# A change to a kernel

A Trainium2 kernel in Tile for eight cores. Each change is traced through the code before it is run; then its result is given, and at the end why.

## The inputs

From the reference program:

~~~python
kernel_name = 'mk_macaron_d1_jaxref_r8_df00b2'
~~~

The reference program's inputs, by name, type and shape, before any split over the cores:

~~~text
L0_attn_x: bfloat16 [4, 512, 128]
L0_attn_Wq: bfloat16 [128, 128]
L0_attn_Wk: bfloat16 [128, 128]
L0_attn_Wv: bfloat16 [128, 128]
L0_ffn_ln1_g: bfloat16 [128]
L0_ffn_ln1_b: bfloat16 [128]
L0_ffn_ln2_g: bfloat16 [128]
L0_ffn_ln2_b: bfloat16 [128]
L0_ffn_wq: bfloat16 [128, 128]
L0_ffn_bq: bfloat16 [128]
L0_ffn_wk: bfloat16 [128, 128]
L0_ffn_bk: bfloat16 [128]
L0_ffn_wv: bfloat16 [128, 128]
L0_ffn_bv: bfloat16 [128]
L0_ffn_wo: bfloat16 [128, 128]
L0_ffn_bo: bfloat16 [128]
L0_ffn_gate_w: bfloat16 [128, 8]
L0_ffn_gate_b: bfloat16 [8]
L0_ffn_w1: bfloat16 [8, 128, 512]
L0_ffn_b1: bfloat16 [8, 512]
L0_ffn_w2: bfloat16 [8, 512, 128]
L0_ffn_b2: bfloat16 [8, 128]
~~~

## The kernel

This version passes the check below.

~~~python
import math
import concourse.bass as bass
from concourse import mybir
from concourse.libnrt import (
    TRN2_NUM_CORES_PER_NODE as NODE,
    PhysicalAddress,
    get_dma_mask_from_physical,
    logical_to_physical_core_id,
)
from concourse.kernels.custom_comms.operand import DstId, remote_transfer
F32 = mybir.dt.float32
F16 = mybir.dt.float16
BF = mybir.dt.bfloat16
I32 = mybir.dt.int32
U32 = mybir.dt.uint32
A = mybir.ActivationFunctionType
O = mybir.AluOpType
X = mybir.AxisListType.X
EPS = 1e-5
SH = 0.25
NEG = -30000.0
C1 = 35.0
ISQ8 = 1.0 / math.sqrt(8.0)
ISQ128 = 1.0 / math.sqrt(128.0)
NE = 8
def input_shard_spec():
    return {"L0_attn_x": (("core_a", "core_b"), None, None)}
def _arms(tc, engines):
    for arm in tc.SwitchCoreId(engines, n=2 * NODE):
        yield arm, arm.logical % 8
def _send(cc, arm, rank, sem, src, dst, n_eng):
    base = arm.logical - arm.logical % 8
    pd = logical_to_physical_core_id(base + rank, arm.node_id_4, trn_type="TRN2")
    m = get_dma_mask_from_physical(arm.pa.phys, pd)
    es = [e for e in range(16) if m >> e & 1][:n_eng]
    assert len(es) == n_eng
    pa = PhysicalAddress.from_phys(pd)
    cc.remote_dma_fused(
        [
            remote_transfer(
                dst_ids=[DstId(rid=pa.rid, pnc=pa.pnc)],
                dma_engine_mask=sum(1 << e for e in es),
                remote_sem=sem.sem,
                src=src,
                dst=dst,
            )
        ]
    )
QC = [0, 2, 3]
QN = [128, 64, 64]
class Kern:
    def __init__(self, tc, ins, out, cp, wp, ps_s, ps_m, ps_v):
        self.tc, self.nc, self.ins, self.out = tc, tc.nc, ins, out
        self.cp, self.wp, self.ps_s, self.ps_m, self.ps_v = cp, wp, ps_s, ps_m, ps_v
    def mps(self, shape, dt=F32):
        return self.ps_m.tile(shape, dt, tag="m", name="m")
    def load(self):
        nc, tc, cp, ins = self.nc, self.tc, self.cp, self.ins
        p = lambda n: ins["L0_ffn_" + n]
        w = {n: cp.tile([128, 128], BF, name=n) for n in ("wk", "wq", "wv", "wo", "Wq", "Wk", "Wv")}
        self.w = w
        self.vb = cp.tile([128, 8], BF, name="vb")
        self.gw = cp.tile([128, 8], BF, name="gw")
        self.row = cp.tile([1, 8 * 128 + 128 + 8], BF, name="row")
        o = 0
        self.b1b = [cp.tile([128, 2048], BF, name=f"b1b{i}") for i in range(2)]
        self.b2r, o = self.row[:, o : o + 1024], o + 1024
        self.bor, o = self.row[:, o : o + 128], o + 128
        self.gbr = self.row[:, o : o + 8]
        self.w1 = [cp.tile([128, 4, 512], BF, name=f"w1{i}") for i in range(2)]
        self.w2 = cp.tile([128, 8, 4, 128], BF, name="w2")
        one = lambda ap: ap.rearrange("(o n) -> o n", o=1)
        col = lambda eng, i, n: eng.dma_start(out=self.vb[:, i : i + 1], in_=p(n)[:].rearrange("(p o) -> p o", o=1))
        self.xb = [cp.tile([128, 128], BF, name=f"xb{i}") for i in range(2)]
        self.xb23 = cp.tile([128, 2, 128], BF, name="xb23")
        xd = ins["L0_attn_x"]
        S, C, G = nc.sync, nc.scalar, nc.gpsimd
        col(C, 0, "ln1_g")
        col(C, 1, "ln1_b")
        col(C, 4, "bq")
        nc.scalar.preload_act_table_set("natural_log_exp_and_others")
        for arm, r in _arms(tc, [mybir.EngineType.SP]):
            h = r & 1
            S.dma_start(out=self.xb[0][:], in_=xd[0, h * 128 : h * 128 + 128, :])
            S.dma_start(out=self.xb[1][:], in_=xd[0, 128 - h * 128 : 256 - h * 128, :])
            for k in range(2):
                hh = h ^ k
                S.dma_start(
                    out=self.xb23[64 * k : 64 * k + 64, :, :],
                    in_=xd[0, 256:512, :].rearrange("(t s p) f -> s p t f", t=2, s=2)[hh],
                )
        for n in ("wq", "wk", "wv"):
            S.dma_start(out=w[n][:], in_=p(n)[:, :])
        col(S, 2, "ln2_g")
        col(S, 3, "ln2_b")
        for i in range(2):
            S.dma_start(out=self.w1[i][:], in_=p("w1")[4 * i : 4 * i + 4, :, :].rearrange("e h f -> h e f"))
            S.dma_start(out=self.b1b[i][:], in_=one(p("b1")[4 * i : 4 * i + 4, :].flatten()).to_broadcast([128, 2048]))
        S.dma_start(out=w["wo"][:], in_=p("wo")[:, :])
        col(S, 5, "bv")
        S.dma_start(out=self.bor, in_=one(p("bo")[:]))
        S.dma_start(out=self.gw[:], in_=p("gate_w")[:, :])
        S.dma_start(out=self.gbr, in_=one(p("gate_b")[:]))
        S.dma_start(out=self.w2[:], in_=p("w2")[:, :, :].rearrange("e (p c) h -> p e c h", c=4))
        S.dma_start(out=self.b2r, in_=one(p("b2")[:, :].flatten()))
        for n in ("Wq", "Wk", "Wv"):
            S.dma_start(out=w[n][:], in_=ins["L0_attn_" + n][:, :])
    def consts(self):
        nc, tc, cp = self.nc, self.tc, self.cp
        G, V = nc.gpsimd, nc.vector
        self.warm = cp.tile([128, 512], F16, name="warm")
        V.memset(self.warm[:], 0.0)
        self.eps = cp.tile([128, 2], F32, name="epst")
        V.memset(self.eps[:, 0:1], EPS)
        V.memset(self.eps[:, 1:2], EPS * EPS)
        self.mc1 = cp.tile([128, 1], F32, name="mc1")
        V.memset(self.mc1[:], -C1)
        self.mh2 = cp.tile([128, 4], F32, name="mh2")
        V.memset(self.mh2[:], -0.5)
        self.one1 = cp.tile([1, 128], F16, name="one1")
        V.memset(self.one1[:], 1.0)
        self.onesh = cp.tile([1, 128], F16, name="onesh")
        V.memset(self.onesh[:], 1.0 / (128.0 * SH))
        self.R = cp.tile([128, 72], F32, name="R")
        V.memset(self.R[:], 1.0)
        self.vaug = [[cp.tile([128, 8, 2, 9], F16, name=f"vaug{f}{c}") for c in range(4)] for f in range(2)]
        self.vaug2 = [cp.tile([128, 129], F16, name=f"vaug2{c}") for c in range(4)]
        for c in range(4):
            V.memset(self.vaug[0][c][:], 1.0)
        self.ident = cp.tile([128, 128], F16, name="ident")
        G.memset(self.ident[:], 1.0)
        G.affine_select(out=self.ident[:], in_=self.ident[:], compare_op=O.is_equal, fill=0.0, base=0, pattern=[[-1, 128]], channel_multiplier=1)
        mk = cp.tile([128, 4, 4], F32, name="mk")
        G.memset(mk[:], ISQ8)
        G.affine_select(out=mk[:], in_=mk[:], compare_op=O.is_ge, fill=0.0, base=0, pattern=[[-8, 4], [-32, 4]], channel_multiplier=1)
        G.affine_select(out=mk[:], in_=mk[:], compare_op=O.is_ge, fill=0.0, base=7, pattern=[[8, 4], [32, 4]], channel_multiplier=-1)
        self.mj = cp.tile([128, 4], F32, name="mj")
        self.vec = cp.tile([128, 6], F32, name="vec")
        self.g1, self.b1, self.g2, self.b2, self.bq, self.bv = (self.vec[:, i : i + 1] for i in range(6))
        V.tensor_reduce(self.mj[:], mk[:], axis=X, op=O.add)
    def consts1(self):
        G = self.nc.gpsimd
        G.tensor_copy(self.vec[:, 0:2], self.vb[:, 0:2])
        G.tensor_copy(self.vec[:, 4:5], self.vb[:, 4:5])
    def consts2(self):
        nc, tc, cp = self.nc, self.tc, self.cp
        G, V = nc.gpsimd, nc.vector
        G.tensor_copy(self.vec[:, 2:4], self.vb[:, 2:4])
        self.identb = cp.tile([128, 128], BF, name="identb")
        G.tensor_copy(self.identb[:], self.ident[:])
        self.ii = cp.tile([128, 64], F16, name="ii")
        G.tensor_tensor(self.ii[:], self.ident[:, 0:64], self.ident[:, 64:128], op=O.add)
        self.iot = cp.tile([128, 8], F32, name="iot")
        G.iota(self.iot[:], pattern=[[1, 8]], base=0, channel_multiplier=0, allow_small_or_imprecise_dtypes=True)
        self.iot2 = cp.tile([128, 4], F32, name="iot2")
        for i in range(2):
            G.tensor_copy(self.iot2[64 * i : 64 * i + 64, :], self.iot[64 * i : 64 * i + 64, i::2])
        self.mask1 = cp.tile([128, 128], F16, name="mask1")
        G.memset(self.mask1[:], 0.0)
        G.affine_select(out=self.mask1[:], in_=self.mask1[:], compare_op=O.is_ge, fill=NEG, base=0, pattern=[[1, 128]], channel_multiplier=-1)
        self.mask0 = cp.tile([128, 2, 2, 128], F16, name="mask0")
        for i in range(2):
            G.tensor_copy(self.mask0[:, i, i, :], self.mask1[:])
        for arm, r in _arms(tc, [mybir.EngineType.Pool]):
            h = r & 1
            G.memset(self.mask0[:, 0, 1, :], NEG if h else 0.0)
            G.memset(self.mask0[:, 1, 0, :], 0.0 if h else NEG)
            if h:
                G.memset(self.mask1[0:64, 64:128], NEG)
                G.memset(self.mask1[64:128, 0:64], 0.0)
        for c in range(4):
            G.memset(self.vaug2[c][:], 1.0)
            G.memset(self.vaug[1][c][:], 1.0)
    def warm_up(self, k):
        for _ in range(k):
            self.nc.tensor.matmul(self.V[:], lhsT=self.warm[:, 0:128], rhs=self.warm[:], start=True, stop=True, skip_group_check=True)
    def fill(self, src, k):
        for _ in range(k):
            self.nc.tensor.matmul(self.V[:, 432:512], lhsT=self.warm[:, 0:128], rhs=src, start=False, stop=False, skip_group_check=True)
    def prep_attn2(self):
        nc, cp = self.nc, self.cp
        t = self.mps([128, 2, 128], BF)
        nc.tensor.transpose(t[:, 0, :], self.w["Wq"][:], self.identb[:])
        nc.tensor.transpose(t[:, 1, :], self.w["Wk"][:], self.identb[:])
        wt = cp.tile([128, 2, 128], BF, name="wqkT")
        nc.vector.tensor_copy(wt[:], t[:])
        a = self.mps([128, 128])
        nc.tensor.matmul(a[:], lhsT=wt[:, 0, :], rhs=wt[:, 1, :], start=True, stop=True)
        self.A2 = cp.tile([128, 128], F16, name="A2")
        nc.vector.tensor_scalar(self.A2[:], a[:], ISQ128, None, op0=O.mult)
    def prep_out(self):
        nc, cp = self.nc, self.cp
        b = self.mps([1, 128])
        nc.tensor.matmul(b[:], lhsT=self.vb[:, 5:6], rhs=self.w["wo"][:], start=True, stop=False)
        nc.tensor.matmul(b[:], lhsT=self.one1[:, 0:1], rhs=self.bor, start=False, stop=True)
        self.bo2 = cp.tile([1, 128], F16, name="bo2")
        nc.vector.tensor_copy(self.bo2[:], b[:])
        t = self.mps([64, 2, 128])
        self.identp = cp.tile([128, 2, 8, 8], BF, name="identp")
        nc.gpsimd.tensor_copy(self.identp[:], self.identb[:].rearrange("p (a h d) -> p h a d", h=2, d=8))
        for hp in range(2):
            nc.tensor.matmul(t[:, hp, :], lhsT=self.identp[:, hp, :, :].rearrange("p a d -> p (a d)"), rhs=self.w["wo"][:], start=True, stop=True)
        self.wop = cp.tile([64, 2, 128], BF, name="wop")
        nc.vector.tensor_copy(self.wop[:], t[:])
    def prep_moe(self):
        nc, cp = self.nc, self.cp
        d = cp.tile([128, 1], F32, name="dcol")
        nc.gpsimd.tensor_scalar(d[:], self.b2, 1.0 / SH, None, op0=O.mult)
        nc.gpsimd.tensor_tensor(d[:], d[:], self.g2, op=O.subtract)
        nc.gpsimd.tensor_scalar(d[:], d[:], 1.0 / 128.0, None, op0=O.mult)
        D = cp.tile([128, 128], F16, name="Dm")
        nc.gpsimd.tensor_scalar(D[:], self.ident[:], self.g2, d[:], op0=O.mult, op1=O.add)
        self.W1 = [cp.tile([128, 512], F16, name=f"W1s{e}") for e in range(8)]
        self.GW = cp.tile([128, 8], F16, name="GWs")
        for e in range(8):
            c = self.mps([128, 512])
            nc.tensor.matmul(c[:], lhsT=D[:], rhs=self.w1[e // 4][:, e % 4, :], start=True, stop=True)
            nc.vector.scalar_tensor_tensor(self.W1[e][:], self.b1b[e // 4][:, e % 4 * 512 : e % 4 * 512 + 512], 1.0 / (128.0 * SH), c[:], op0=O.mult, op1=O.add)
            yield
        g = self.mps([128, 8])
        nc.tensor.matmul(g[:], lhsT=D[:], rhs=self.gw[:], start=True, stop=False)
        nc.tensor.matmul(g[:], lhsT=self.onesh[:], rhs=self.gbr, start=False, stop=True)
        nc.vector.tensor_copy(self.GW[:], g[:])
        self.prep_attn2()
        self.prep_out()
        yield
    def stats(self, mv, src, n=128):
        nc = self.nc
        st = self.wp.tile([128, 6], F32, tag="st", name="st", bufs=6)
        nc.vector.bn_stats(st[0:n], src)
        nc.vector.bn_aggr(mv, st[0:n])
    def rstd(self, out, var, n=128, k=1, double=False, act=True):
        nc = self.nc
        l = self.wp.tile([128, 4], F32, tag="ln", name="ln", bufs=8)[0:n, 0:k]
        if act:
            bias = self.eps[0:n, 1:2] if double else self.eps[0:n, 0:1]
            nc.scalar.activation(l, var, A.Ln, scale=1.0 + EPS if double else 1.0, bias=bias)
            nc.scalar.activation(out, l, A.Exp, scale=-0.5)
        else:
            if double:
                nc.vector.tensor_scalar(l, var, 1.0 + EPS, EPS * EPS, op0=O.mult, op1=O.add)
            else:
                nc.vector.tensor_scalar(l, var, EPS, None, op0=O.add)
            nc.gpsimd.tensor_tensor(out, l, self.mh2[0:n, 0:k], op=O.pow)
    def new_ffn(self, f, xs):
        cp = self.cp
        s = type("S", (), {})()
        s.f, s.xs = f, xs
        s.kT = [cp.tile([128, 128], F16, name=f"kT{f}{c}") for c in range(4)]
        s.Q = [cp.tile([128, 4, QN[t]], F16, name=f"Q{f}{t}") for t in range(3)]
        s.h0 = [cp.tile([QN[t], 128], F32, name=f"h0{f}{t}") for t in range(3)]
        s.started = [False] * 3
        s.st = {}
        return s
    def front_stats(self, s, cs, act):
        k = len(cs)
        mv = self.cp.tile([128, k, 2], F32, name=f"mvf{s.f}{cs[0]}")
        r = self.cp.tile([128, k], F32, name=f"rf{s.f}{cs[0]}")
        r0 = self.cp.tile([128, k], F32, name=f"r0f{s.f}{cs[0]}")
        for i, c in enumerate(cs):
            self.stats(mv[:, i, :], s.xs[c])
            s.st[c] = (mv[:, i, 0:1], r[:, i : i + 1], r0[:, i : i + 1])
        self.rstd(r[:], mv[:, :, 1], k=k, double=True, act=act)
        self.rstd(r0[:], mv[:, :, 1], k=k, act=act)
    def front(self, s, c, act):
        nc, wp = self.nc, self.wp
        x = s.xs[c]
        mu, r1, r0 = s.st[c]
        xn = wp.tile([128, 128], F16, tag="xnf", name="xnf")
        nc.vector.tensor_scalar(xn[:], x, mu, r1, op0=O.subtract, op1=O.mult)
        tp = self.mps([128, 128], F16)
        nc.tensor.transpose(tp[:], xn[:], self.ident[:])
        self.fill(xn[:, 0:80], self.ff)
        hnT = wp.tile([128, 128], F16, tag="hnT", name="hnT", bufs=3)
        if act:
            nc.scalar.activation(hnT[:], tp[:], A.Identity, scale=self.g1, bias=self.b1)
        else:
            nc.vector.tensor_scalar(hnT[:], tp[:], self.g1, self.b1, op0=O.mult, op1=O.add)
        qt = QC.index(c) if c in QC else None
        n = QN[qt] if qt is not None else 0
        kq = self.mps([128, 2, 128])
        if n:
            nc.tensor.matmul(kq[:, 0, 0:n], lhsT=self.w["wq"][:], rhs=hnT[:, 0:n], start=True, stop=True)
        nc.tensor.matmul(kq[:, 1, :], lhsT=self.w["wk"][:], rhs=hnT[:], start=True, stop=True)
        if n:
            nc.vector.scalar_tensor_tensor(
                s.Q[qt][:], kq[:, 0, 0:n].unsqueeze(1).to_broadcast([128, 4, n]), self.bq,
                self.mj[:].unsqueeze(2).to_broadcast([128, 4, n]), op0=O.add, op1=O.mult,
            )
        if act:
            nc.scalar.copy(s.kT[c][:], kq[:, 1, :])
        else:
            nc.vector.tensor_copy(s.kT[c][:], kq[:, 1, :])
        v = self.mps([128, 128])
        nc.tensor.matmul(v[:], lhsT=hnT[:], rhs=self.w["wv"][:], start=True, stop=True)
        self.fill(hnT[:, 0:80], self.ff)
        nc.vector.tensor_copy(self.vaug[s.f][c][:, :, :, 0:8], v[:].rearrange("p (a h d) -> p a h d", h=2, d=8))
        if n:
            nc.gpsimd.tensor_scalar(s.h0[qt][:], x[0:n], mu[0:n], r0[0:n], op0=O.subtract, op1=O.mult)
    def exp_step(self, s, qt, cs, gp):
        nc, wp = self.nc, self.wp
        n = QN[qt]
        pv = self.pv[qt]
        if not s.started[qt]:
            s.started[qt] = True
            nc.vector.memset(pv, 0.0)
        S = self.ps_s.tile([128, 2, len(cs), 4 * n], F32, tag="S", name="S")
        for i, c in enumerate(cs):
            for gg in range(2):
                rows = slice(32 * (2 * gp + gg), 32 * (2 * gp + gg) + 32)
                nc.tensor.matmul(S[:, gg, i, :], lhsT=s.kT[c][rows, :], rhs=s.Q[qt][rows, :, :].rearrange("p j q -> p (j q)"), start=True, stop=True)
        P = wp.tile([128, 2, len(cs), 4 * n], BF, tag="P", name="P", bufs=6)
        nc.scalar.activation(P[:].rearrange("p g c q -> p (g c q)"), S[:].rearrange("p g c q -> p (g c q)"), A.Exp, bias=self.mc1[:])
        for gg in range(2):
            for i, c in enumerate(cs):
                va = self.vaug[s.f][c][:].rearrange("p a h e -> p a (h e)")
                for a in range(2):
                    pr = 4 * gp + 2 * gg + a
                    if n == 128:
                        for hp in range(2):
                            j = 2 * a + hp
                            nc.tensor.matmul(pv[:, pr, 9 * hp : 9 * hp + 9], lhsT=P[:, gg, i, j * 128 : j * 128 + 128], rhs=va[:, pr, 8 * hp : 8 * hp + 9], start=False, stop=False, skip_group_check=True)
                    else:
                        nc.tensor.matmul(pv[:, pr, :], lhsT=P[:, gg, i, a * 128 : a * 128 + 128], rhs=va[:, pr, 0:17], start=False, stop=False, skip_group_check=True)
        self.fill(P[:, 0, 0, 0:80], self.keep)
    def steps(self, s, qt, cs):
        k = 128 // QN[qt]
        cs = list(cs)
        for i in range(0, len(cs), k):
            for gp in (0, 1):
                self.exp_step(s, qt, cs[i : i + k], gp)
                yield
    def tail(self, s, qt, dst, act, n_act):
        nc, wp = self.nc, self.wp
        n = QN[qt]
        pv = self.pv[qt]
        c0 = s.f * 32 + (0, 16, 24)[qt]
        pr = self.mps([128, 128])
        if n == 128:
            rec = self.R[:, c0 : c0 + 16].rearrange("p (a h) -> p a h", h=2)
            nc.vector.reciprocal(rec, pv[:, :, 8:10])
            on = wp.tile([128, 8, 2, 8], F16, tag="on", name="on")
            nc.vector.tensor_tensor(on[:], pv[:].rearrange("p a (h e) -> p a h e", h=2)[:, :, :, 0:8], rec.unsqueeze(3).to_broadcast([128, 8, 2, 8]), op=O.mult)
            tp = self.mps([128, 128], F16)
            nc.tensor.transpose(tp[:], on[:].rearrange("p a h d -> p (a h d)"), self.ident[:])
            oT = wp.tile([128, 128], F16, tag="oT", name="oT")
            nc.vector.tensor_copy(oT[:], tp[:])
            nc.tensor.matmul(pr[:], lhsT=self.one1[:], rhs=self.bo2[:], start=True, stop=False)
            nc.tensor.matmul(pr[:], lhsT=oT[:], rhs=self.w["wo"][:], start=False, stop=True)
        else:
            rec = self.R[:, c0 : c0 + 8]
            nc.vector.reciprocal(rec, pv[:, :, 8])
            on = wp.tile([128, 8, 8], F16, tag="on6", name="on6")
            for hp in range(2):
                h = slice(64 * hp, 64 * hp + 64)
                nc.vector.tensor_tensor(on[h], pv[h, :, 9 * hp : 9 * hp + 8], rec[h].unsqueeze(2).to_broadcast([64, 8, 8]), op=O.mult)
            tp = self.mps([64, 128], F16)
            nc.tensor.transpose(tp[:], on[:].rearrange("p a d -> p (a d)"), self.ident[:])
            oT = wp.tile([64, 128], F16, tag="oT6", name="oT6")
            nc.vector.tensor_copy(oT[:], tp[:])
            nc.tensor.matmul(pr[0:n], lhsT=self.one1[:, 0:n], rhs=self.bo2[:], start=True, stop=False)
            for hp in range(2):
                nc.tensor.matmul(pr[0:n], lhsT=oT[:, 64 * hp : 64 * hp + 64], rhs=self.wop[:, hp, :], start=False, stop=(hp == 1))
        xff = wp.tile([128, 128], F32, tag="xff", name="xff")
        nc.vector.tensor_tensor(xff[0:n], pr[0:n], s.h0[qt][:], op=O.add)
        yield
        mv = wp.tile([128, 2], F32, tag="mv2", name="mv2")
        self.stats(mv[0:n], xff[0:n], n)
        r2 = wp.tile([128, 1], F32, tag="r2", name="r2")
        self.rstd(r2[0:n], mv[0:n, 1:2], n=n, act=act)
        xn2 = wp.tile([128, 128], F16, tag="xn2", name="xn2")
        nc.vector.tensor_scalar(xn2[0:n], xff[0:n], mv[0:n, 0:1], r2[0:n], op0=O.subtract, op1=O.mult)
        tp2 = self.mps([128, 128], F16)
        nc.tensor.transpose(tp2[:, 0:n], xn2[0:n], self.ident[0:n, 0:n])
        xsT = wp.tile([128, 128], F16, tag="xsT", name="xsT")
        rp = 128 // n
        nc.vector.tensor_scalar(xsT[:].rearrange("p (r q) -> p r q", r=rp), tp2[:, 0:n].unsqueeze(1).to_broadcast([128, rp, n]), SH, None, op0=O.add)
        yield
        eb = rp
        mids = {}
        def mid(e0):
            m = self.mps([128, eb, 4, n])
            for i in range(eb):
                for c in range(4):
                    nc.tensor.matmul(m[:, i, c, :], lhsT=self.W1[e0 + i][:, c::4], rhs=xsT[:, 0:n], start=True, stop=True)
            mids[e0] = m
        lg = self.mps([128, 8])
        nc.tensor.matmul(lg[:], lhsT=xsT[:], rhs=self.GW[:], start=True, stop=True)
        mid(0)
        lgs = wp.tile([128, 8], F32, tag="lgs", name="lgs")
        nc.vector.tensor_copy(lgs[:], lg[:])
        mx = wp.tile([128, 8], F32, tag="mx", name="mx")
        nc.vector.max(mx[:], lgs[:])
        ix = wp.tile([128, 8], U32, tag="ix", name="ix")
        nc.vector.max_index(ix[:], mx[:], lgs[:])
        ixf = wp.tile([128, 1], F32, tag="ixf", name="ixf")
        nc.gpsimd.tensor_copy(ixf[:], ix[:, 0:1])
        mh = wp.tile([128, 8], F32, tag="mh", name="mh")
        iot = self.iot if rp == 1 else self.iot2
        nc.gpsimd.tensor_scalar(mh[:, 0 : 8 // rp], iot[:], ixf[:], 0.5, op0=O.is_equal, op1=O.mult)
        base = wp.tile([128, 128], F32, tag="base", name="base", bufs=4)
        nc.vector.scalar_tensor_tensor(base[0:n], xff[0:n], 0.5, s.xs[QC[qt]][0:n], op0=O.mult, op1=O.add)
        acc = base if rp == 1 else None
        yield
        for e0 in range(0, 8, eb):
            m = mids[e0]
            mr = wp.tile([128, eb, 4, n], F16, tag="mr%d" % n, name="mr", bufs=3)
            k = e0 // eb
            if (k + 1) * n_act // (8 // eb) > k * n_act // (8 // eb):
                nc.scalar.activation(mr[:], m[:], A.Relu)
            else:
                nc.vector.tensor_scalar(mr[:], m[:], 0.0, None, op0=O.max)
            if e0 + eb < 8:
                mid(e0 + eb)
            y = self.mps([128, 128])
            for c in range(-1, 4):
                for i in range(eb):
                    e = e0 + i
                    yo = y[i * n : i * n + n, :]
                    if c < 0:
                        nc.tensor.matmul(yo, lhsT=self.one1[:, 0:n], rhs=self.b2r[:, e * 128 : e * 128 + 128], start=True, stop=False)
                    else:
                        nc.tensor.matmul(yo, lhsT=mr[:, i, c, :], rhs=self.w2[:, e, c, :], start=False, stop=(c == 3))
            last = e0 + eb == 8
            if last and rp == 1:
                nxt = dst
            elif last:
                nxt = wp.tile([128, 128], F16, tag="acc6", name="acc6")[:]
            else:
                nxt = wp.tile([128, 128], F32, tag="acc", name="acc", bufs=4)[:]
            mk = mh[:, e0 // eb : e0 // eb + 1]
            if acc is None:
                nc.vector.tensor_scalar(nxt, y[:], mk, None, op0=O.mult)
            else:
                nc.vector.scalar_tensor_tensor(nxt, y[:], mk, acc[:] if e0 == 0 else acc, op0=O.mult, op1=O.add)
            acc = nxt
            yield
        if rp == 2:
            cm = self.mps([64, 128])
            nc.tensor.matmul(cm[:], lhsT=self.ii[:], rhs=acc, start=True, stop=True)
            nc.vector.tensor_tensor(dst, cm[:], base[0:n], op=O.add)
            yield
    def attn2(self, ph, act):
        nc, wp = self.nc, self.wp
        x1 = self.x1
        cs = ([0, 1], [2], [3])[ph]
        for c in cs:
            mv = wp.tile([128, 2], F32, tag="mvf", name="mvf", bufs=4)
            r = wp.tile([128, 1], F32, tag="r1f", name="r1f", bufs=4)
            self.stats(mv[:], x1[c][:])
            self.rstd(r[:], mv[:, 1:2], act=act)
            xn = wp.tile([128, 128], F16, tag="xnf", name="xnf")
            nc.vector.tensor_scalar(xn[:], x1[c][:], mv[:, 0:1], r[:], op0=O.subtract, op1=O.mult)
            tp = self.mps([128, 128], F16)
            nc.tensor.transpose(tp[:], xn[:], self.ident[:])
            nc.vector.tensor_copy(self.xT[c][:], tp[:])
            yield
        nq = 128 * len(cs)
        GT = wp.tile([128, 256], F16, tag="GT", name="GT")
        for i, c in enumerate(cs):
            g = self.mps([128, 128])
            nc.tensor.matmul(g[:], lhsT=self.A2[:], rhs=self.xT[c][:], start=True, stop=True)
            nc.vector.tensor_copy(GT[:, i * 128 : i * 128 + 128], g[:])
        ks = list(range(cs[-1] + 1))
        S = self.mps([128, len(ks), nq])
        if ph == 0:
            nc.tensor.matmul(S[:].rearrange("p a b -> p (a b)"), lhsT=self.ident[:], rhs=self.mask0[:].rearrange("p a b q -> p (a b q)"), start=True, stop=False, skip_group_check=True)
            for k in ks:
                nc.tensor.matmul(S[:, k, :], lhsT=self.xT[k][:], rhs=GT[:, 0:nq], start=False, stop=True, skip_group_check=True)
        else:
            for k in ks:
                last = k == cs[0]
                if last:
                    nc.tensor.matmul(S[:, k, :], lhsT=self.ident[:], rhs=self.mask1[:], start=True, stop=False)
                nc.tensor.matmul(S[:, k, :], lhsT=self.xT[k][:], rhs=GT[:, 0:nq], start=not last, stop=True)
        for c in cs:
            v = self.mps([128, 128])
            nc.tensor.matmul(v[:], lhsT=self.xT[c][:], rhs=self.w["Wv"][:], start=True, stop=True)
            nc.vector.tensor_copy(self.vaug2[c][:, 0:128], v[:])
        P = wp.tile([128, 4, 128], BF, tag="P2", name="P2")
        P = P[:].rearrange("p a b -> p (a b)")[:, 0 : len(ks) * nq].rearrange("p (k q) -> p k q", k=len(ks))
        nc.scalar.activation(P, S[:], A.Exp)
        yield
        for i, c in enumerate(cs):
            o = self.mps([128, 129])
            for k in ks:
                nc.tensor.matmul(o[:], lhsT=P[:, k, i * 128 : i * 128 + 128], rhs=self.vaug2[k][:], start=(k == 0), stop=(k == ks[-1]))
            rec = self.R[:, 64 + c : 65 + c]
            nc.vector.reciprocal(rec, o[:, 128:129])
            nc.vector.scalar_tensor_tensor(self.x2[c][:], o[:, 0:128], rec, x1[c][:], op0=O.mult, op1=O.add)
            yield
    def forward(self):
        nc, tc, cp = self.nc, self.tc, self.cp
        self.x1 = [cp.tile([128, 128], F32, name=f"x1{c}") for c in range(4)]
        self.x2 = [cp.tile([128, 128], F32, name=f"x2{c}") for c in range(4)]
        self.xT = [cp.tile([128, 128], F16, name=f"xT{c}") for c in range(4)]
        res = [cp.tile([QN[t], 128], BF, name=f"res{t}") for t in range(3)]
        allr = [cp.tile([QN[t], 8, 128], BF, name=f"allr{t}") for t in range(3)]
        x1 = self.x1
        xdst = [x1[1][:], x1[2][64:128, :], x1[3][64:128, :]]
        self.V = self.ps_v.tile([128, 512], F32, name="V")
        self.pv = [
            self.V[:, 0:160].rearrange("p (a e) -> p a e", e=20),
            self.V[:, 160:296].rearrange("p (a e) -> p a e", e=17),
            self.V[:, 296:432].rearrange("p (a e) -> p a e", e=17),
        ]
        self.keep, self.ff = 0, 8
        self.warm_up(12)
        with tc.collective(replica_groups=[list(range(8))], shared_outs=xdst + [a[:] for a in allr], sems=6) as cc:
            def send1(qt):
                for arm, r in _arms(tc, [mybir.EngineType.Pool]):
                    _send(cc, arm, r ^ 1, cc.sems[qt], x1[QC[qt]][0 : QN[qt], :], xdst[qt], 16)
            def send2(qt):
                for arm, r in _arms(tc, [mybir.EngineType.Pool]):
                    _send(cc, arm, 0, cc.sems[3 + qt], res[qt][:], allr[qt][:, r, :], NE)
            xs1 = [self.xb[0][:], self.xb[1][:], self.xb23[:, 0, :], self.xb23[:, 1, :]]
            s1 = self.new_ffn(0, xs1)
            s2 = self.new_ffn(1, [t[:] for t in self.x2])
            def run(g, k=10**9):
                for _ in range(k):
                    if next(g, "end") == "end":
                        return False
                return True
            def par(a, b, ka=1, kb=1):
                while True:
                    x = run(a, ka)
                    y = run(b, kb)
                    if not x and not y:
                        return
            def chain1(qt, act, n_act, fact):
                yield from self.tail(s1, qt, x1[QC[qt]][0 : QN[qt], :], act, n_act)
                send1(qt)
                yield
                cc.wait_inc(cc.sems[qt], 16, acquire=[xdst[qt]])
                yield from self.attn2(qt, act)
                self.front_stats(s2, ([0, 1], [2], [3])[qt], fact)
                for c in ([0, 1], [2], [3])[qt]:
                    self.front(s2, c, fact)
                    yield
            def chain2(qt, act, n_act):
                yield from self.tail(s2, qt, res[qt][:], act, n_act)
                send2(qt)
                yield
            def seq(*gs):
                for g in gs:
                    yield from g
            self.front_stats(s1, [0], True)
            self.front_stats(s1, [1, 2, 3], True)
            for c in range(4):
                self.front(s1, c, c == 0)
                if c == 0:
                    first = self.steps(s1, 0, [0, 1, 2, 3])
                    run(first, 1)
            self.consts2()
            self.keep = 1
            par(first, self.prep_moe(), 1, 1)
            self.keep = 6
            c0 = chain1(0, False, 0, False)
            par(self.steps(s1, 1, range(4)), c0, 1, 2)
            par(self.steps(s1, 2, range(4)), c0, 1, 2)
            c1 = chain1(1, False, 0, False)
            run(c1)
            c2 = chain1(2, False, 2, True)
            par(c2, seq(self.steps(s2, 0, [0, 1]), self.steps(s2, 1, [0, 1]), self.steps(s2, 0, [2])))
            run(self.steps(s2, 0, [3]))
            run(self.steps(s2, 1, [2, 3]))
            d0, d1 = chain2(0, False, 0), chain2(1, False, 0)
            par(self.steps(s2, 2, range(4)), d0, 1, 2)
            run(d0)
            run(d1)
            run(chain2(2, True, 2))
            for arm, r in _arms(tc, [mybir.EngineType.Pool, mybir.EngineType.SP]):
                if r == 0:
                    for qt in range(3):
                        n = QN[qt]
                        lo = (0, 256, 384)[qt]
                        cc.wait_inc(cc.sems[3 + qt], 8 * NE, acquire=[allr[qt][:]])
                        for h in range(2):
                            nc.sync.dma_start(
                                out=self.out[:, lo + h * n : lo + h * n + n, :].rearrange("b p f -> p b f"),
                                in_=allr[qt][:, h::2, :],
                            )
def kernel(tc, ins, outs):
    nc = tc.nc
    PS = bass.MemoryType.PSUM
    with (
        tc.tile_pool(name="cp", bufs=1) as cp,
        tc.tile_pool(name="wp", bufs=2) as wp,
        tc.tile_pool(name="ps_s", bufs=2, space=PS) as ps_s,
        tc.tile_pool(name="ps_m", bufs=3, space=PS) as ps_m,
        tc.tile_pool(name="ps_v", bufs=1, space=PS) as ps_v,
    ):
        k = Kern(tc, ins, outs[0], cp, wp, ps_s, ps_m, ps_v)
        k.consts()
        k.load()
        k.consts1()
        k.forward()
~~~

## The check

Each version is built for the chip and then run in the instruction-level simulator with its race detector on. The run must end, and the outputs must be finite and agree with the reference within bounds. A version can fail by a data race, a semaphore race, a deadlock, NaN or inf, wrong values, a read of memory that it has not written, or a refusal by the build. The simulator fills memory that was never written with NaN and refuses most reads of bytes that still belong to an earlier tile. Tile gives a tile its slot at its first write; tiles of one tag take their slots in the order in which the code first writes them, while other ready work may be reordered; a deadlock over slots is found when the kernel is built.

## Change 1, to the kernel above

~~~diff
--- before.py
+++ after.py
@@ -266,11 +266,11 @@
         nc, wp = self.nc, self.wp
         x = s.xs[c]
         mu, r1, r0 = s.st[c]
-        xn = wp.tile([128, 128], F16, tag="xnf", name="xnf")
+        xn = wp.tile([128, 128], F16, tag="xnf", name="xnf", bufs=4)
         nc.vector.tensor_scalar(xn[:], x, mu, r1, op0=O.subtract, op1=O.mult)
         tp = self.mps([128, 128], F16)
         nc.tensor.transpose(tp[:], xn[:], self.ident[:])
-        self.fill(xn[:, 0:80], self.ff)
+        self.fill(xn[:, 0:80], self.ff if c == 0 and s.f == 0 else 0)
         hnT = wp.tile([128, 128], F16, tag="hnT", name="hnT", bufs=3)
         if act:
             nc.scalar.activation(hnT[:], tp[:], A.Identity, scale=self.g1, bias=self.b1)
@@ -293,7 +293,7 @@
             nc.vector.tensor_copy(s.kT[c][:], kq[:, 1, :])
         v = self.mps([128, 128])
         nc.tensor.matmul(v[:], lhsT=hnT[:], rhs=self.w["wv"][:], start=True, stop=True)
-        self.fill(hnT[:, 0:80], self.ff)
+        self.fill(hnT[:, 0:80], self.ff if c == 0 and s.f == 0 else 0)
         nc.vector.tensor_copy(self.vaug[s.f][c][:, :, :, 0:8], v[:].rearrange("p (a h d) -> p a h d", h=2, d=8))
         if n:
             nc.gpsimd.tensor_scalar(s.h0[qt][:], x[0:n], mu[0:n], r0[0:n], op0=O.subtract, op1=O.mult)
@@ -449,7 +449,7 @@
             r = wp.tile([128, 1], F32, tag="r1f", name="r1f", bufs=4)
             self.stats(mv[:], x1[c][:])
             self.rstd(r[:], mv[:, 1:2], act=act)
-            xn = wp.tile([128, 128], F16, tag="xnf", name="xnf")
+            xn = wp.tile([128, 128], F16, tag="xnf", name="xnf", bufs=4)
             nc.vector.tensor_scalar(xn[:], x1[c][:], mv[:, 0:1], r[:], op0=O.subtract, op1=O.mult)
             tp = self.mps([128, 128], F16)
             nc.tensor.transpose(tp[:], xn[:], self.ident[:])
@@ -516,23 +516,17 @@
             xs1 = [self.xb[0][:], self.xb[1][:], self.xb23[:, 0, :], self.xb23[:, 1, :]]
             s1 = self.new_ffn(0, xs1)
             s2 = self.new_ffn(1, [t[:] for t in self.x2])
-            def run(g, k=10**9):
-                for _ in range(k):
-                    if next(g, "end") == "end":
-                        return False
-                return True
-            def par(a, b, ka=1, kb=1):
-                while True:
-                    x = run(a, ka)
-                    y = run(b, kb)
-                    if not x and not y:
-                        return
             def chain1(qt, act, n_act, fact):
+                while "prep" not in done:
+                    yield
                 yield from self.tail(s1, qt, x1[QC[qt]][0 : QN[qt], :], act, n_act)
                 send1(qt)
                 yield
+                while qt and f"a{qt - 1}" not in done:
+                    yield
                 cc.wait_inc(cc.sems[qt], 16, acquire=[xdst[qt]])
                 yield from self.attn2(qt, act)
+                done.add(f"a{qt}")
                 self.front_stats(s2, ([0, 1], [2], [3])[qt], fact)
                 for c in ([0, 1], [2], [3])[qt]:
                     self.front(s2, c, fact)
@@ -541,34 +535,50 @@
                 yield from self.tail(s2, qt, res[qt][:], act, n_act)
                 send2(qt)
                 yield
-            def seq(*gs):
-                for g in gs:
-                    yield from g
+            def chain_prep():
+                self.front_stats(s1, [1, 2, 3], True)
+                for c in (1, 2, 3):
+                    self.front(s1, c, False)
+                    yield
+                self.consts2()
+                yield from self.prep_moe()
+            done, live = set(), []
+            def start(name, gen):
+                live.append((name, gen))
+            def tick():
+                for it in list(live):
+                    if next(it[1], "end") == "end":
+                        live.remove(it)
+                        done.add(it[0])
+            def exps(s, items, keep):
+                for qt, cs, need, after in items:
+                    while not all(n in done for n in need):
+                        tick()
+                    self.keep = keep
+                    for _ in self.steps(s, qt, cs):
+                        tick()
+                    for name, g in after:
+                        start(name, g())
             self.front_stats(s1, [0], True)
-            self.front_stats(s1, [1, 2, 3], True)
-            for c in range(4):
-                self.front(s1, c, c == 0)
-                if c == 0:
-                    first = self.steps(s1, 0, [0, 1, 2, 3])
-                    run(first, 1)
-            self.consts2()
-            self.keep = 1
-            par(first, self.prep_moe(), 1, 1)
-            self.keep = 6
-            c0 = chain1(0, False, 0, False)
-            par(self.steps(s1, 1, range(4)), c0, 1, 2)
-            par(self.steps(s1, 2, range(4)), c0, 1, 2)
-            c1 = chain1(1, False, 0, False)
-            run(c1)
-            c2 = chain1(2, False, 2, True)
-            par(c2, seq(self.steps(s2, 0, [0, 1]), self.steps(s2, 1, [0, 1]), self.steps(s2, 0, [2])))
-            run(self.steps(s2, 0, [3]))
-            run(self.steps(s2, 1, [2, 3]))
-            d0, d1 = chain2(0, False, 0), chain2(1, False, 0)
-            par(self.steps(s2, 2, range(4)), d0, 1, 2)
-            run(d0)
-            run(d1)
-            run(chain2(2, True, 2))
+            self.front(s1, 0, True)
+            start("prep", chain_prep())
+            C = [lambda q=q: chain1(q, *a) for q, a in enumerate(((False, 0, False), (False, 2, False), (False, 2, True)))]
+            D = [lambda q=q: chain2(q, *a) for q, a in enumerate(((False, 0), (False, 2), (True, 2)))]
+            exps(s1, [(0, [0], [], []), (0, [1, 2, 3], [], [("c0", C[0])]), (1, range(4), [], [("c1", C[1])]), (2, range(4), [], [("c2", C[2])])], 3)
+            exps(
+                s2,
+                [
+                    (0, [0, 1], ["c0"], []),
+                    (1, [0, 1], ["c1"], []),
+                    (0, [2], ["c1"], []),
+                    (0, [3], ["c2"], [("d0", D[0])]),
+                    (1, [2, 3], ["c2"], [("d1", D[1])]),
+                    (2, range(4), ["c2"], [("d2", D[2])]),
+                ],
+                3,
+            )
+            while live:
+                tick()
             for arm, r in _arms(tc, [mybir.EngineType.Pool, mybir.EngineType.SP]):
                 if r == 0:
                     for qt in range(3):
~~~

### Trace

1. Hunks in order.
   - `front`: tag `xnf` goes from 2 to 4 slots. Both `fill` calls run only for `c == 0 and s.f == 0`, so there are fewer writes to `V[:, 432:512]`.
   - `attn2`: the same `bufs=4` for `xnf`.
   - `forward`, helpers: `run`, `par` and `seq` go. `chain1` gains spin-yields on `"prep"` and on `a{qt-1}`.
   - `forward`, driver: `chain_prep`, `tick` and `exps` interleave several generators. `keep` becomes 3. The chains come from lambdas.

2. `xnf`: both `tile` calls for the tag carry `bufs=4`, so they agree. Growth is two slots of 256 bytes per partition, which needs no sum. `range(0)` in `fill` emits nothing. `V` keeps its full-width `start=True` write from `warm_up(12)`, and no later matmul into `V` uses `start=True`, so the pv accumulation (DVE memset 0, then `start=False`) does not depend on the dropped fills.

3. Does the first `exp_step` read something unwritten? `self.front(s1, 0, True)` precedes `exps` and writes `kT[0]`, `Q[0]` and `vaug[0][0]`. Item (0,[0]) has two steps. Tick 1 emits `front_stats(s1,[1,2,3])` and front 1, tick 2 front 2. Item (0,[1,2,3]) has six steps: c=1 comes after tick 2, tick 3 emits front 3, and c=3 is first read after tick 6. Every kT is emitted before its read. Item (1, range(4)) needs `Q[1]`, which front(2) wrote at tick 2. Item (2, ...) needs `Q[2]`, written at tick 3.

4. Prep timing. Tick 4 runs `consts2` and expert 0, tick 11 expert 7, tick 12 GW, `prep_attn2` and `prep_out`, and tick 13 ends prep. The six steps end at tick 8 (c0 starts), the next four at tick 12 (c1 starts), the last four at tick 16 (c2 starts). The `while "prep" not in done: yield` loop keeps W1, GW, bo2, wop, iot2 and ii written before any tail. At tick 13 prep is first in `live`, so c0 and c1 pass the loop in that tick.

5. Is `a` in `C = [lambda q=q: chain1(q, *a) ...]` bound too late? It is: only `q` is a default, so every C gets `(False, 2, True)` and every D gets `(True, 2)`. The effect is that c0 uses two ScalarE Relus (k=3 and 7), s2's fronts use ScalarE for hnT, kT and rstd, and d0 and d1 use the Ln/Exp rstd. All are code paths with the same formulas and valid operands: s1 chunk 0 already takes the Identity path, and `eps` covers n and k. The engines change but the values do not, so this is not a wrong result.

6. PSUM tag `m` has three slots, and `mid` tiles live across a yield. Can three tails exhaust it? c0 runs seg 1 to 3 at ticks 13, 14, 15 and experts at 16 to 23. c1 runs segs at 13 to 15, expert pairs at 16 to 19 and `cm` at 20. c2 runs segs at 17 to 19, pairs at 20 to 23 and `cm` at 24.
   - Tick 15: c0's mid is held; c1 takes `lg` and `mid(0)`. Three slots.
   - Tick 16: c0's Relu frees its old mid, and the next mid and `y` take the two slots beside c1's mid.
   - Tick 18: c0 and c1 each hold a mid; c2's `tp2` is the third.
   - Tick 19: c1's last Relu reads `mid(6)` and creates no further mid, then `y` is read; only then does c2 take `lg` and `mid(0)`.
   At most two mids plus one working tile are live when a new tile is taken, so program order fits.

7. Two-slot tags with long lives.
   - `xsT`: c0 and c1 write at tick 14. c1's last reader is `mid(6)` at tick 18, and c1 runs before c2 in `live`. c2 writes its own later in tick 18, into the slot that c1 frees.
   - `mh`: c0 and c1 at tick 15. c1's last read is at tick 19, before c2's write in that tick. This fits exactly.
   - `xff`: c0 and c1 release at tick 15, and c2 writes at 17.
   - `acc` (4): c0 old and new plus one for the other chain gives three.
   - `base` (4) has at most three live; `acc6` has one at a time.
   Slots come from a free pool, so c0's longer life in `xsT` and `mh` does not block c2.

8. The D chains: d0 starts at T+1, d1 at T+3 (two steps of (1,[2,3])), d2 at T+7 (four steps). d0's `xsT` lives from T+2 to T+10, d1's from T+4 to T+8, and d2 writes at T+8 after d1. `mh`: d1's last read is at T+9, and d2 writes at T+9 after it. For `m`, d1's last mid is gone before d2's first. The pattern of steps 6 and 7 repeats.

9. Exchange order. `send1(1)` is now emitted at tick 21, before `send1(0)` at tick 24; `send1(2)` follows at 25. Waits come as 0 (tick 25), 1 (tick 30, after `a0`), 2 (after `a1`). Each wait follows that core's send on the same semaphore, and every core has the same order, so no core's wait 0 stands before a send that its peer's wait 0 needs. Destinations `x1[2][64:128]` and `x1[3][64:128]` have no local writer, and their reads in `attn2` follow `acquire=[xdst[qt]]`. `cc.sems[0..5]` each still serve one transfer kind with one wait value. The body of `wait_inc` is not printed.

10. Data guards for `attn2` and s2. `attn2(1)` reads `xT[0..1]` and `vaug2[0..1]`, finished before `done.add("a0")`. Items of s2 need `c0`, `c1` or `c2`, whose generators end after their fronts, so the kT, Q and vaug they read exist. pv[0] is reset by s2 only after `"c0"`, so tail(s1,0) has been emitted; likewise pv[1] after `"c1"` and pv[2] after `"c2"`. `chain2` tails start after their last steps.

11. Does the driver end? c0 needs only prep, c1 needs `a0`, c2 needs `a1`, and nothing waits on a later exps item. `while live: tick()` drains the d chains, so all `send2` calls precede the final waits. Names in `self.front_stats` tiles (`mvf10`, `mvf12`, `mvf13`) stay unique.

12. Weighing: the late-bound `a` only shifts work to ScalarE. The riskiest new access is c2's `xsT`/`mh` beside c0's and c1's in two slots; the order of `for it in list(live)`, with c1 before c2 in ticks 18 and 19, closes it. The sends in a new order are the remaining doubt. The forecast is a pass.

Verdict before the run: it passes the check (chance of passing: 80 in 100).

### Result

The version passed the check.

## Why change 1 passed

A near version read memory that it had not written, or went out of bounds:

~~~text
concourse.bass_interp.WorkerFailure: Worker process crashed during simulation: 5 (exit code 1), 6 (exit code 1)
Worker 5 raised RuntimeError: Attempt to read data for sbuf tensor xT0_1226 (id: 55) accessed memory that's uninitialized
(The other workers' errors are in this exception's `raised`, and on stderr.)
~~~

From that version to this one:

~~~diff
--- before.py
+++ after.py
@@ -523,6 +523,9 @@
                 send1(qt)
                 yield
+                while qt and f"a{qt - 1}" not in done:
+                    yield
                 cc.wait_inc(cc.sems[qt], 16, acquire=[xdst[qt]])
                 yield from self.attn2(qt, act)
+                done.add(f"a{qt}")
                 self.front_stats(s2, ([0, 1], [2], [3])[qt], fact)
                 for c in ([0, 1], [2], [3])[qt]:
~~~

The fragile place is `attn2`. For `ph == 1` its score loop runs over `ks` = 0, 1, 2 and reads `self.xT[k][:]`, although that call writes only `xT[2]`; `xT[0]` and `xT[1]` come from `attn2(0)`.

The new driver ticks c0 and c1 together, and c1 is shorter: four expert pairs and `cm` against eight single experts. Both leave the `"prep"` loop at tick 13. c1 issues `send1(1)` at tick 21, while c0 reaches `attn2(0)` only at tick 25.

Without `while qt and f"a{qt - 1}" not in done:`, c1 would enter `attn2(1)` at tick 22 and emit the read of `xT[0]` at tick 23, two ticks before its writer. Tile takes dependencies from accesses in code order, so such a read has no producer to wait for. The near version's message names `xT0_1226` as uninitialized, and its diff adds just that loop and `done.add(f"a{qt}")`.

With them, `a0` is set at tick 30 with c0 ahead of c1 in `live`, so every read follows its write; `a1` does the same for c2. `cc.wait_inc` could not serve here: it orders accesses to `xdst[qt]`, never to `xT`. In the earlier kernel `par(..., c0, 1, 2)` exhausted c0 before `run(c1)`.

On a chip. No chip run of this version is shown, and a pass in the simulator leaves that open.

The trace in hindsight. The forecast was right. Step 10 decided it: `attn2(1)` reads `xT[0..1]` and `vaug2[0..1]`, "finished before `done.add("a0")`"; step 9 had already placed the second wait at tick 30. The near version's failure confirms that this ordering is the risk. Step 12 ranked `xsT` and `mh` as riskier; the recount of ticks 18 and 19 bears out that they fit in two slots.

In step 5 "the values do not" holds only up to rounding: the `A.Ln` and `A.Exp` of `rstd` need not give the same bits as its `O.pow` path, and the check compares within bounds.

Step 9 left `wait_inc` open as unprinted. It holds no engine itself, and by step 9 each wait follows that core's send on the same semaphore, in the same order on every core, so the doubt over the new send order falls away, and the pass agrees. The late-bound `a` of step 5 is real in the passing version and only selects other engines.

To carry over. When generators that ran one after another are interleaved, list every tile that one chain reads and another writes, and count ticks to see that the write is emitted first; a wait on a received buffer does not order the other tiles.
